# A change to a kernel

A Trainium2 kernel in raw Bass. Each change is traced through the code before it is run; then its result is given, and at the end why.

## The inputs

From the reference program:

~~~python
kernel_name = 'mk_gnn_ffn_d2_gnn_r8_4e0767'
~~~

The reference program's inputs, by name, type and shape:

~~~text
x: float32 [1250, 512]
src: int32 [20000]
dst: int32 [20000]
edge_attr_4: float32 [20000, 4]
edge_attr_8: float32 [20000, 8]
edge_weight: float32 [20000]
L0_gnn_weight: float32 [512, 512]
L0_gnn_bias: float32 [512]
L0_ffn_ln1_g: float32 [512]
L0_ffn_ln1_b: float32 [512]
L0_ffn_wq: float32 [512, 512]
L0_ffn_wk: float32 [512, 512]
L0_ffn_wv: float32 [512, 512]
L0_ffn_wo: float32 [512, 512]
L0_ffn_ln2_g: float32 [512]
L0_ffn_ln2_b: float32 [512]
L0_ffn_wr: float32 [512, 64]
L0_ffn_w1: float32 [64, 512, 256]
L0_ffn_b1: float32 [64, 256]
L0_ffn_w2: float32 [64, 256, 512]
L0_ffn_b2: float32 [64, 512]
L1_gnn_W_up0: float32 [128, 128]
L1_gnn_W_up1: float32 [128, 128]
L1_gnn_W_mlp1: float32 [8, 64]
L1_gnn_W_mlp2: float32 [64, 64]
L1_gnn_W_mlp3: float32 [64, 64]
L1_gnn_W_mlp4: float32 [64, 512]
L1_gnn_W_out0: float32 [256, 128]
L1_gnn_W_out1: float32 [256, 128]
L1_ffn_router_w1: float32 [128, 512]
L1_ffn_router_b1: float32 [128]
L1_ffn_router_w2: float32 [8, 128]
L1_ffn_router_b2: float32 [8]
L1_ffn_norm_s_w: float32 [512]
L1_ffn_norm_s_b: float32 [512]
L1_ffn_norm_t_w: float32 [512]
L1_ffn_norm_t_b: float32 [512]
L1_ffn_sp_in_w: float32 [4, 1536, 512]
L1_ffn_sp_in_b: float32 [4, 1536]
L1_ffn_sp_out_w: float32 [4, 512, 512]
L1_ffn_sp_out_b: float32 [4, 512]
L1_ffn_tq_w: float32 [4, 512, 512]
L1_ffn_tq_b: float32 [4, 512]
L1_ffn_tk_w: float32 [4, 512, 512]
L1_ffn_tk_b: float32 [4, 512]
L1_ffn_tv_w: float32 [4, 512, 512]
L1_ffn_tv_b: float32 [4, 512]
L1_ffn_tp_w: float32 [4, 512, 512]
L1_ffn_tp_b: float32 [4, 512]
L1_ffn_cross_in_w: float32 [1536, 512]
L1_ffn_cross_in_b: float32 [1536]
L1_ffn_cross_out_w: float32 [512, 512]
L1_ffn_cross_out_b: float32 [512]
L1_ffn_norm_mlp_w: float32 [512]
L1_ffn_norm_mlp_b: float32 [512]
L1_ffn_mlp_w1: float32 [2048, 512]
L1_ffn_mlp_b1: float32 [2048]
L1_ffn_mlp_w2: float32 [512, 2048]
L1_ffn_mlp_b2: float32 [512]
~~~

## The kernel

This version passes the check below. Parts that the changes do not touch are left out, as marked.

~~~python
from contextlib import ExitStack, contextmanager
import numpy as np
import concourse.bass as bass
from concourse import mybir
F32 = mybir.dt.float32
BF16 = mybir.dt.bfloat16
I32 = mybir.dt.int32
U32 = mybir.dt.uint32
ALU = mybir.AluOpType
ACT = mybir.ActivationFunctionType
AX = mybir.AxisListType.X
N = 1250
D = 512
TN = 125
NT = N // TN
DC = D // 128
E = 20000
# ... lines 18 to 25 stand in the diff
EXPERTS = 64
CAP = 2 * (N * 2 // EXPERTS)
CAPW = 96
FF = 256
MLP = 4 * D
EPS = 1e-5
SILU_GAIN = 1.679177
COLS = [slice(0, 512), slice(512, 1024), slice(1024, N)]
PCOL = {}
# ... lines 35 to 38 left out
    PCOL[_n] = slice(_at, _at + _w)
# ... lines 40 to 44 left out
def stage(nc, *names):
    sems = [nc.alloc_semaphore(f"{n}_{nc.next_id()}") for n in names]
    with nc.Block() as block:
        yield (block, *sems)
    nc.clear_and_free_semaphores(sems)
    nc.all_engine_barrier()
class Chain:
    def __init__(self, eng, sem):
        self.eng, self.sem, self.n = eng, sem, 0
    def mark(self, ins):
        self.n += 1
        ins.then_inc(self.sem, 1)
    def step(self, ins):
        self.mark(ins)
        self.eng.wait_ge(self.sem, self.n)
    def join(self):
        self.eng.wait_ge(self.sem, self.n)
# ... lines 62 to 66 left out
        def _(sp):
            sp.dma_start(c.pcol[:, :], c.pcol_d).then_inc(loaded, 16)
            sp.wait_ge(loaded, 16)
# ... lines 70 to 90 left out
def normalize(nc, c, src, first_out=None, last_out=None, double=False, targets=(), column=None):
    column = column or (lambda k: slice(128 * k, 128 * k + 128))
    with ExitStack() as ctx:
        sb = lambda name, shape, dt=F32: ctx.enter_context(nc.sbuf_tensor(f"{name}_{nc.next_id()}", shape, dt))
# ... lines 95 to 100 left out
        ps = ctx.enter_context(nc.psum_tensor(f"ln_ps_{nc.next_id()}", [128, 4, 512], F32))
# ... lines 102 to 180 left out
        sb = lambda name, shape, dt=F32: ctx.enter_context(nc.sbuf_tensor(f"{name}_{nc.next_id()}", shape, dt))
# ... lines 182 to 184 left out
        bias = sb("pt_bias", [TN, width]) if bias_d is not None else None
        ps = ctx.enter_context(nc.psum_tensor(f"pt_ps_{nc.next_id()}", [128, 4, 512], F32))
# ... lines 187 to 241 left out
        sb = lambda name, shape, dt=F32: ctx.enter_context(nc.sbuf_tensor(f"{name}_{nc.next_id()}", shape, dt))
        w = sb("pf_w", [128, DC, 128 * nout])
        bias = sb("pf_bias", [128, nout])
        ps = ctx.enter_context(nc.psum_tensor(f"pf_ps_{nc.next_id()}", [128, 6, 512], F32))
# ... lines 246 to 248 left out
            def _(sp):
                e = sp.value_load(pick, min_val=0, max_val=3) if pick is not None else None
                sp.dma_start(w[:, :, :], w_d(e)).then_inc(weights, 16)
                sp.dma_start(bias[:, :], bias_d(e)).then_inc(weights, 16)
                sp.wait_ge(weights, 32)
# ... lines 254 to 278 left out
                def _(act):
                    act.wait_ge(weights, 32)
                    for u, (o, s) in enumerate(units):
                        act.wait_ge(summed, u + 1)
                        act.activation(dst_t[:, o, s], ps[:, u % 6, 0:s.stop - s.start], func,
                                       bias=bias[:, o:o + 1]).then_inc(done, 1)
# ... lines 285 to 288 left out
        sb = lambda name, shape, dt=F32: ctx.enter_context(nc.sbuf_tensor(f"{name}_{nc.next_id()}", shape, dt))
# ... lines 290 to 337 left out
                def _(dve):
                    for b in (bq, bk, bv):
                        dve.memset(b[:, :], 0.0).then_inc(zeroed, 1)
                    dve.wait_ge(zeroed, 3)
            @block.sync
            def _(sp):
                e = sp.value_load(pick, min_val=0, max_val=3) if pick is not None else None
                load_pair(sp, e, 0, loaded)
            @block.gpsimd
            def _(pool):
                scale_q(pool, loaded, scaled)
# ... lines 349 to 366 left out
                def _(pool):
                    scale_q(pool, loaded, scaled)
# ... lines 369 to 526 left out
def sort_edges(nc, c, key_d, other_d, w_d, a4_d, a8_d, table_d, tile_base):
    with ExitStack() as ctx:
        sb = lambda name, shape, dt=F32: ctx.enter_context(nc.sbuf_tensor(f"{name}_{nc.next_id()}", shape, dt))
# ... lines 530 to 543 left out
        count = sb("so_count", [128, NT])
# ... lines 545 to 549 left out
        slot = sb("so_slot", [TN, EC])
# ... lines 551 to 554 left out
        ps = ctx.enter_context(nc.psum_tensor(f"so_ps_{nc.next_id()}", [128, 8, 512], F32))
# ... lines 556 to 558 left out
        with stage(nc, "loaded", "own", "zeroed", "hot", "counted", "placed", "filled", "sent") as (
# ... lines 560 to 639 left out
            def _(pool):
                pool.wait_ge(placed, 1)
                pool.wait_ge(filled, 16)
                for t in range(EC):
                    pool.indirect_dma_start(table_d, bass.IndirectOffsetOnAxis(ap=slot_i[:, t:t + 1], axis=0),
                                            rows[:, t, :], None).then_inc(sent, 16)
                pool.wait_ge(sent, 16 * EC)
def graph_sum0(nc, c, table_d, tile_base, support_d, x_d, bias_d, out_d):
    with ExitStack() as ctx:
# ... lines 649 to 657 stand in the diff
            def _(sp):
                sp.dma_start(acc[:, :, :], tiles_of(x_d)).then_inc(loaded, 16)
                sp.dma_start(bias[:, :], bias_d.to_broadcast((TN, D))).then_inc(loaded, 16)
            @block.vector
            def _(dve):
                dve.wait_ge(loaded, 32)
                for i in range(NT):
# ... lines 665 to 706 stand in the diff
                sp.dma_start(tiles_of(out_d), acc[:, :, :]).then_inc(stored, 16)
                sp.wait_ge(stored, 16)
def route_tokens(nc, c, xn_t, wr_d, b2_d, slot_tok, y_row, gate, moe_bias_d):
    with ExitStack() as ctx:
        sb = lambda name, shape, dt=F32: ctx.enter_context(nc.sbuf_tensor(f"{name}_{nc.next_id()}", shape, dt))
        wr = sb("rt_w", [128, DC, EXPERTS])
# ... lines 713 to 719 left out
        hot = sb("rt_hot", [TN, 2, NT, EXPERTS], BF16)
        both = sb("rt_both", [TN, NT, EXPERTS], BF16)
        before = sb("rt_before", [TN, NT, EXPERTS])
# ... lines 723 to 730 left out
        ps = ctx.enter_context(nc.psum_tensor(f"rt_ps_{nc.next_id()}", [128, 8, 512], F32))
        with stage(nc, "loaded", "own", "logits", "shifted", "exps", "hot_ready", "ranked", "named_ready", "tokens",
# ... lines 733 to 736 left out
            def _(sp):
                sp.dma_start(wr[:, :, :], wr_d).then_inc(loaded, 16)
                sp.dma_start(b2[:, :], b2_d).then_inc(loaded, 16)
                sp.wait_ge(kept, NT)
                sp.dma_start(tiles_of(moe_bias_d), yb[:, :, :]).then_inc(stored, 16)
                sp.wait_ge(stored, 16)
            @block.tensor
            def _(pe):
# ... lines 745 to 751 left out
                for i in range(NT):
                    dst = ps[0:TN, 2 + i // 8, EXPERTS * (i % 8):EXPERTS * (i % 8) + EXPERTS]
# ... lines 754 to 780 left out
            def _(dve):
# ... lines 782 to 835 left out
                for i in range(NT):
                    own.mark(dve.tensor_scalar(spread[:, i, :], c.iota[0:TN, 0:EXPERTS], expert[:, 0, i:i + 1],
                                               gate[:, 0, i:i + 1], ALU.is_equal, ALU.mult))
                    own.mark(dve.tensor_scalar(mine[:, i, :], c.iota[0:TN, 0:EXPERTS], expert[:, 1, i:i + 1],
                                               gate[:, 1, i:i + 1], ALU.is_equal, ALU.mult))
                own.join()
                dve.tensor_tensor(spread[:, :, :], spread[:, :, :], mine[:, :, :], ALU.add).then_inc(spread_ready, 1)
# ... lines 843 to 866 stand in the diff
                dve.tensor_copy(ids[:, :], slot_tok[:, :]).then_inc(ready, 1)
                dve.memset(x_t[:, :, :, :], 0.0).then_inc(ready, 1)
# ... lines 869 to 933 stand in the diff
                            if e >= 2:
                                act.wait_ge(h_sum, e - 1)
                            for k in range(DC):
                                ins = act.activation(x_t[:, e % 2, k, 0:CAP], pt[:, e % 2, 128 * k:128 * k + CAP], ACT.Identity,
                                                     bias=c.pcol[:, PCOL["ln2_b"]][:, k:k + 1],
                                                     scale=c.pcol[:, PCOL["ln2_g"]][:, k:k + 1])
                            ins.then_inc(xt_ready, 1)
                        if e >= 1:
                            f = e - 1
# ... lines 943 to 978 stand in the diff
        ids = sb("cb_ids", [TN, 2, NT], I32)
        got = sb("cb_got", [TN, 2, NT, D])
        acc = sb("cb_acc", [TN, NT, D])
        part = sb("cb_part", [TN, 2, NT, D])
        rows = y_d.rearrange("e s d -> (e s) d")
        with stage(nc, "ready", "loaded", "loaded1", "got0", "got1", "own", "stored") as (
                block, ready, loaded, loaded1, got0, got1, own_s, stored):
            @block.sync
            def _(sp):
                sp.dma_start(acc[:, :, :], tiles_of(parts[0])).then_inc(loaded, 16)
# ... lines 989 to 1017 left out
def edge_mlp(nc, c, table_d, w_d, h_d):
    HG = GE // 2
    W = HG * TE
    HW = W // 2
    with ExitStack() as ctx:
        sb = lambda name, shape, dt=F32: ctx.enter_context(nc.sbuf_tensor(f"{name}_{nc.next_id()}", shape, dt))
        edges = sb("em_edges", [128, NS, ROW])
        attr = sb("em_attr", [128, NS, 8])
        w1 = sb("em_w1", [GE * 8, HG, 128])
# ... lines 1027 to 1029 left out
        ps = ctx.enter_context(nc.psum_tensor(f"em_ps_{nc.next_id()}", [128, 8, 512], F32))
        with stage(nc, "zeroed", "loaded", "wts", "packed") as (block, zeroed, loaded, wts, packed):
            @block.vector
            def _(dve):
                dve.memset(w1[:, :, :], 0.0).then_inc(zeroed, 1)
                dve.memset(w23[:, :, :], 0.0).then_inc(zeroed, 1)
                dve.wait_ge(loaded, 16)
                dve.tensor_copy(attr[:, :, :], edges[:, :, 8:16]).then_inc(packed, 1)
                dve.wait_ge(packed, 1)
# ... lines 1039 to 1049 left out
        with stage(nc, "turned", "copied", "s1", "s2", "s3", "a1", "a2", "a3", "st0", "st1") as (
# ... lines 1051 to 1053 left out
            def _(pe):
                for g in range(GROUPS + 3):
# ... lines 1056 to 1060 left out
                    for layer in range(3):
# ... lines 1062 to 1070 left out
                        for half in range(2):
                            dst = ps[:, 2 * layer + half, :]
# ... lines 1073 to 1083 left out
            def _(dve):
                for g in range(GROUPS):
                    dve.wait_ge(turned, g + 1)
                    if g >= 2:
                        dve.wait_ge(s1, 2 * (g - 1))
                    dve.tensor_copy(a_t[:, g % 2, :], ps[0:GE * 8, 6 + g % 2, 0:TE]).then_inc(copied, 1)
            @block.scalar
            def _(act):
                for g in range(GROUPS + 3):
                    for layer in range(3):
# ... lines 1094 to 1101 left out
                        for half in range(2):
                            act.wait_ge(s[layer], 2 * t + half + 1)
                            act.activation(h[:, layer, t % 2, half * HW:(half + 1) * HW],
                                           ps[:, 2 * layer + half, 0:HW], ACT.Silu,
                                           scale=(8 ** -0.5, SILU_GAIN / 8, SILU_GAIN / 8)[layer]).then_inc(a[layer], 1)
            @block.sync
            def _(sp):
                for g in range(GROUPS):
                    sp.wait_ge(a3, 2 * (g + 1))
                    sp.dma_start(h_d[g, :, :], h[:, 2, g % 2, :]).then_inc(st[g % 2], 16)
                for x in st:
                    sp.wait_ge(x, 16 * GROUPS // 2)
def up_project(nc, c, x_t, up_d, out_d):
    with ExitStack() as ctx:
        sb = lambda name, shape, dt=F32: ctx.enter_context(nc.sbuf_tensor(f"{name}_{nc.next_id()}", shape, dt))
        up = sb("up_w", [128, 2, 128])
        y = sb("up_y", [TN, NT, D])
        ps = ctx.enter_context(nc.psum_tensor(f"up_ps_{nc.next_id()}", [128, 4, 512], F32))
        with stage(nc, "loaded", "summed", "copied", "stored") as (block, loaded, summed, copied, stored):
            @block.sync
            def _(sp):
                for n in range(2):
                    sp.dma_start(up[:, n, :], up_d[n]).then_inc(loaded, 16)
                sp.wait_ge(copied, NT)
                sp.dma_start(tiles_of(out_d), y[:, :, :]).then_inc(stored, 16)
                sp.wait_ge(stored, 16)
# ... lines 1128 to 1138 left out
            def _(act):
                for i in range(NT):
                    act.wait_ge(summed, i + 1)
                    act.activation(y[:, i, :], ps[0:TN, i % 4, :], ACT.Copy, scale=128 ** -0.5).then_inc(copied, 1)
def graph_sum1(nc, c, table_d, tile_base, nodes_d, h_d, w4_d, out0_d, out1_d, x_d, out_d):
    HG = GE // 2
    with ExitStack() as ctx:
        sb = lambda name, shape, dt=F32: ctx.enter_context(nc.sbuf_tensor(f"{name}_{nc.next_id()}", shape, dt))
        acc = sb("g1_acc", [TN, NT, 2 * D])
        w4 = sb("g1_w4", [128, 2, D])
# ... lines 1149 to 1161 stand in the diff
                @block.vector
                def _(dve):
                    dve.memset(acc[:, :, :], 0.0).then_inc(own_s, 1)
                    dve.memset(w4[:, :, :], 0.0).then_inc(own_s, 1)
                    dve.wait_ge(own_s, 2)
                @block.sync
                def _(sp):
                    for n in range(2):
                        sp.dma_start(wo[:, 0, n, :], out0_d[128 * n:128 * n + 128, :]).then_inc(loaded, 16)
                        sp.dma_start(wo[:, 1, n, :], out1_d[128 * n:128 * n + 128, :]).then_inc(loaded, 16)
                    sp.wait_ge(own_s, 2)
                    sp.dma_start(w4[0:64, 0, :], w4_d).then_inc(loaded, 16)
# ... lines 1174 to 1274 stand in the diff
        po = ctx.enter_context(nc.psum_tensor(f"g1_po_{nc.next_id()}", [128, 2, 512], F32))
        gain = SILU_GAIN / 8 / 16 / 10
        with stage(nc, "loaded", "turned", "copied", "summed", "added", "stored") as (
                block, loaded, turned, copied, summed, added, stored):
            @block.sync
            def _(sp):
                sp.dma_start(x[:, :, :], tiles_of(x_d)).then_inc(loaded, 16)
                for i in range(NT):
                    sp.wait_ge(added, i + 1)
                    sp.dma_start(tiles_of(out_d)[:, i, :], x[:, i, :]).then_inc(stored, 16)
                sp.wait_ge(stored, 16 * NT)
            @block.tensor
            def _(pe):
                for i in range(NT):
                    if i >= 2:
                        pe.wait_ge(copied, i - 1)
                    for k in range(8):
                        ins = pe.transpose(p8[:, 2 * (i % 2) + k // 4, TN * (k % 4):TN * (k % 4) + TN],
                                           acc[:, i, 128 * k:128 * k + 128], c.ident[0:TN, 0:TN])
                    ins.then_inc(turned, 1)
# ... lines 1295 to 1301 stand in the diff
                    ins.then_inc(summed, 1)
            @block.scalar
            def _(act):
                for i in range(NT):
                    act.wait_ge(turned, i + 1)
                    if i >= 2:
# ... lines 1308 to 1314 stand in the diff
                dve.wait_ge(loaded, 16)
                for i in range(NT):
                    dve.wait_ge(summed, i + 1)
                    dve.tensor_tensor(x[:, i, 0:128], x[:, i, 0:128], po[0:TN, i % 2, 0:128], ALU.add)
                    xm = x[:, i, 128:512].rearrange("p (v m) -> p m v", m=3)
                    dve.tensor_tensor(xm, xm, po[0:TN, i % 2, 128:512].rearrange("p (m v) -> p m v", m=3),
                                      ALU.add).then_inc(added, 1)
def pick_experts(nc, c, x_d, w1_d, w2_d, b2_d, picked):
    with ExitStack() as ctx:
        sb = lambda name, shape, dt=F32: ctx.enter_context(nc.sbuf_tensor(f"{name}_{nc.next_id()}", shape, dt))
        x = sb("ro_x", [TN, NT, D])
        w1 = sb("ro_w1", [128, DC, 128])
        w2 = sb("ro_w2", [128, 8])
# ... lines 1328 to 1334 left out
        ps = ctx.enter_context(nc.psum_tensor(f"ro_ps_{nc.next_id()}", [128, 3, 512], F32))
# ... lines 1336 to 1338 left out
            def _(sp):
                sp.dma_start(x[:, :, :], tiles_of(x_d)).then_inc(loaded, 16)
                sp.dma_start(w1[:, :, :], w1_d).then_inc(loaded, 16)
                sp.dma_start(w2[:, :], w2_d).then_inc(loaded, 16)
                sp.dma_start(b2[:, :], b2_d).then_inc(loaded, 16)
# ... lines 1344 to 1358 left out
            def _(act):
                act.wait_ge(h_sum, 1)
                act.activation(hid[:, :], ps[:, 1, 0:1], ACT.Gelu, bias=c.pcol[:, PCOL["rt_b1"]]).then_inc(h_ready, 1)
                act.wait_ge(shifted, 1)
                act.activation(row[:, 1, :], row[:, 0, :], ACT.Exp).then_inc(exps, 1)
# ... lines 1364 to 1387 left out
def program(nc, a, out, debug=None):
    dram = lambda name, shape, dt=F32: nc.dram_tensor(name, shape, dt, kind="Internal").ap()
# ... lines 1390 to 1393 left out
        sb = lambda name, shape, dt=F32: ctx.enter_context(nc.sbuf_tensor(name, shape, dt))
        c.pcol_d = a["pcol"]
        c.pcol = sb("pcol", [128, NPCOL])
# ... lines 1397 to 1403 left out
        c.iota = sb("iota", [128, 256])
# ... lines 1405 to 1408 left out
        col = lambda n: c.pcol[:, PCOL[n]]
# ... lines 1410 to 1434 left out
        h_d = dram("h_edges", [GROUPS, 128, GE // 2 * TE])
# ... lines 1436 to 1516 left out
~~~

## The check

Each version is built for the chip and then run in the instruction-level simulator with its race detector on. The run must end, and the outputs must be finite and agree with the reference within bounds. A version can fail by a data race, a semaphore race, a deadlock, NaN or inf, wrong values, a read of memory that it has not written, or a refusal by the build. The simulator fills memory that was never written with NaN and refuses most reads of bytes that still belong to an earlier tile.

## Change 1, to the kernel above

~~~diff
--- before.py
+++ after.py
@@ -18,8 +18,12 @@
 EC = E // TN
 TE = 128
 GE = 14
+GL = 3 * GE
 GROUPS = -(-((E + NT * (TE - 1)) // TE) // GE)
+assert GROUPS % 3 == 0
 NS = GE * GROUPS
+TURNS = NS // GL
+RING = 8
 ROW = 16
 HEADS = 8
 HD = D // HEADS
@@ -649,9 +653,9 @@
         sb = lambda name, shape, dt=F32: ctx.enter_context(nc.sbuf_tensor(f"{name}_{nc.next_id()}", shape, dt))
         acc = sb("g0_acc", [TN, NT, D])
         bias = sb("g0_bias", [TN, D])
-        edges = sb("g0_edges", [128, GE, ROW])
-        got = sb("g0_got", [128, GE, D])
-        hot = sb("g0_hot", [128, GE, TN])
+        edges = sb("g0_edges", [128, GL, ROW])
+        got = sb("g0_got", [128, RING, D])
+        hot = sb("g0_hot", [128, GL, TN])
         ps = ctx.enter_context(nc.psum_tensor(f"g0_ps_{nc.next_id()}", [128, 4, 512], F32))
         with stage(nc, "loaded", "own") as (block, loaded, own_s):
             @block.sync
@@ -665,42 +669,48 @@
                     dve.tensor_tensor(acc[:, i, :], acc[:, i, :], bias[:, :], ALU.add).then_inc(own_s, 1)
                 dve.wait_ge(own_s, NT)
         table = table_d.rearrange("(p t) c -> p t c", p=128)
-        with nc.Fori(0, GROUPS) as g:
-            with stage(nc, "loaded", "hot_ready", "summed", "added", *(f"got{i}" for i in range(GE))) as (
+        with nc.Fori(0, TURNS) as g:
+            with stage(nc, "loaded", "hot_ready", "summed", "added", *(f"got{i}" for i in range(RING))) as (
                     block, loaded, hot_ready, summed, added, *got_s):
                 @block.sync
                 def _(sp):
-                    sp.dma_start(edges[:, :, :], table[:, bass.ds(g * GE, GE), :]).then_inc(loaded, 16)
+                    sp.dma_start(edges[:, :, :], table[:, bass.ds(g * GL, GL), :]).then_inc(loaded, 16)
                     sp.wait_ge(loaded, 16)
                 @block.gpsimd
                 def _(pool):
                     pool.wait_ge(loaded, 16)
                     ids = edges[:, :, :].bitcast(I32)
-                    for i in range(GE):
-                        pool.indirect_dma_start(got[:, i, :], None, support_d,
-                                                bass.IndirectOffsetOnAxis(ap=ids[:, i, 0:1], axis=0)).then_inc(got_s[i], 16)
+                    for i in range(GL):
+                        if i >= RING:
+                            pool.wait_ge(summed, i - RING + 1)
+                        pool.indirect_dma_start(got[:, i % RING, :], None, support_d,
+                                                bass.IndirectOffsetOnAxis(ap=ids[:, i, 0:1], axis=0))\
+                            .then_inc(got_s[i % RING], 16)
                 @block.vector
                 def _(dve):
                     dve.wait_ge(loaded, 16)
-                    for i in range(GE):
-                        dve.tensor_scalar(hot[:, i, :], c.iota[:, 0:TN], edges[:, i, 1:2], edges[:, i, 2:3],
-                                          ALU.is_equal, ALU.mult).then_inc(hot_ready, 1)
-                    for i in range(GE):
-                        at = dve.value_load(tile_base[0:1, bass.ds(g * GE + i, 1)], min_val=0, max_val=NT - 1)
-                        dve.wait_ge(summed, i + 1)
-                        if i:
-                            dve.wait_ge(added, i)
-                        dst = acc[:, bass.ds(at, 1), :].rearrange("p a b -> p (a b)")
-                        dve.tensor_tensor(dst, dst, ps[0:TN, i % 4, :], ALU.add).then_inc(added, 1)
-                    dve.wait_ge(added, GE)
+                    for i in range(GL + 4):
+                        if i < GL:
+                            dve.tensor_scalar(hot[:, i, :], c.iota[:, 0:TN], edges[:, i, 1:2], edges[:, i, 2:3],
+                                              ALU.is_equal, ALU.mult).then_inc(hot_ready, 1)
+                        if i >= 4:
+                            t = i - 4
+                            at = dve.value_load(tile_base[0:1, bass.ds(g * GL + t, 1)], min_val=0, max_val=NT - 1)
+                            dve.wait_ge(summed, t + 1)
+                            if t:
+                                dve.wait_ge(added, t)
+                            dst = acc[:, bass.ds(at, 1), :].rearrange("p a b -> p (a b)")
+                            dve.tensor_tensor(dst, dst, ps[0:TN, t % 4, :], ALU.add).then_inc(added, 1)
+                    dve.wait_ge(added, GL)
                 @block.tensor
                 def _(pe):
-                    for i in range(GE):
+                    for i in range(GL):
                         pe.wait_ge(hot_ready, i + 1)
-                        pe.wait_ge(got_s[i], 16)
+                        pe.wait_ge(got_s[i % RING], 16 * (i // RING + 1))
                         if i >= 4:
                             pe.wait_ge(added, i - 3)
-                        pe.matmul(ps[0:TN, i % 4, :], hot[:, i, :], got[:, i, :], start=True, stop=True).then_inc(summed, 1)
+                        pe.matmul(ps[0:TN, i % 4, :], hot[:, i, :], got[:, i % RING, :], start=True, stop=True)\
+                            .then_inc(summed, 1)
         with stage(nc, "stored") as (block, stored):
             @block.sync
             def _(sp):
@@ -843,24 +853,27 @@
                 dve.wait_ge(tokens, 1)
                 own.step(dve.tensor_copy(slot_tok[:, :], ps[0:CAP, 4, 0:EXPERTS]))
 def run_experts(nc, c, z_d, slot_tok, w1_d, w2_d, y_d):
-    HALF = 4
-    TURN = 2 * HALF
+    TURN, SLOTS, XS = 16, 8, 4
+    MC = FF // 128
     with ExitStack() as ctx:
         sb = lambda name, shape, dt=F32: ctx.enter_context(nc.sbuf_tensor(f"{name}_{nc.next_id()}", shape, dt))
-        w1 = sb("mo_w1", [128, 2, HALF, DC, FF])
-        w2 = sb("mo_w2", [128, 2, HALF, FF // 128, D])
+        w1 = sb("mo_w1", [128, SLOTS, DC, FF])
+        w2 = sb("mo_w2", [128, SLOTS, MC, D])
         ids = sb("mo_ids", [CAP, EXPERTS], I32)
         ids_now = sb("mo_idsnow", [CAP, TURN], I32)
-        b1_now = sb("mo_b1", [128, TURN * FF // 128])
-        x = sb("mo_x", [CAP, TURN, D])
+        b1_now = sb("mo_b1", [128, TURN * MC])
+        x = sb("mo_x", [CAP, XS, D])
         x_t = sb("mo_xt", [128, 2, DC, CAPW])
-        h_t = sb("mo_ht", [128, 2, FF // 128, CAPW])
+        h_t = sb("mo_ht", [128, 2, MC, CAPW])
         y = sb("mo_y", [CAP, 2, D])
         pt = ctx.enter_context(nc.psum_tensor(f"mo_pt_{nc.next_id()}", [128, 2, 512], F32))
         ph = ctx.enter_context(nc.psum_tensor(f"mo_ph_{nc.next_id()}", [128, 2, 512], F32))
         py = ctx.enter_context(nc.psum_tensor(f"mo_py_{nc.next_id()}", [128, 2, 512], F32))
         w1_v = w1_d.rearrange("e (k p) f -> p e k f", p=128)
         w2_v = w2_d.rearrange("e (k p) f -> p e k f", p=128)
+        def load_expert(sp, slot, e, sem):
+            for dst, src in ((w1, w1_v), (w2, w2_v)):
+                sp.dma_start(dst[:, slot, :, :], src[:, bass.ds(e, 1), :, :].rearrange("p e k f -> p (e k) f")).then_inc(sem, 16)
         with stage(nc, "ready", "loaded") as (block, ready, loaded):
             @block.vector
             def _(dve):
@@ -869,65 +882,75 @@
                 dve.wait_ge(ready, 2)
             @block.sync
             def _(sp):
-                load_one(sp, w1[:, 0], w1_v, 0, HALF, loaded)
-                load_one(sp, w2[:, 0], w2_v, 0, HALF, loaded)
-                sp.wait_ge(loaded, 16 * 2 * HALF)
+                for e in range(SLOTS):
+                    load_expert(sp, e, e, loaded)
+                sp.wait_ge(loaded, 32 * SLOTS)
         def turn(g, last):
-            with stage(nc, "ids_ready", "first_done", "half1", "half0", "turned", "xt_ready", "h_sum", "h_ready",
-                       "y_sum", "y_ready", "y0", "y1", *(f"got{i}" for i in range(TURN))) as (
-                    block, ids_ready, first_done, half1, half0, turned, xt_ready, h_sum, h_ready, y_sum, y_ready,
-                    y0, y1, *got_s):
-                stores = (y0, y1)
+            with stage(nc, "now_ready", "turned", "xt_ready", "h_sum", "h_ready", "y_sum", "y_ready", "y0", "y1",
+                       *(f"x{i}" for i in range(XS)), *(f"w{i}" for i in range(SLOTS))) as (
+                    block, now_ready, turned, xt_ready, h_sum, h_ready, y_sum, y_ready, y0, y1, *more):
+                stores, x_in, w_in = (y0, y1), more[:XS], more[XS:]
+                loads = TURN - SLOTS if last else TURN
                 @block.sync
                 def _(sp):
-                    load_one(sp, w1[:, 1], w1_v, g * TURN + HALF, HALF, half1)
-                    load_one(sp, w2[:, 1], w2_v, g * TURN + HALF, HALF, half1)
-                    if not last:
-                        sp.wait_ge(first_done, 1)
-                        load_one(sp, w1[:, 0], w1_v, g * TURN + TURN, HALF, half0)
-                        load_one(sp, w2[:, 0], w2_v, g * TURN + TURN, HALF, half0)
-                        sp.wait_ge(half0, 32 * HALF)
+                    for e in range(loads):
+                        sp.wait_ge(y_sum, e + 1)
+                        load_expert(sp, e % SLOTS, g * TURN + (e + SLOTS), w_in[e % SLOTS])
+                    for s in range(SLOTS):
+                        sp.wait_ge(w_in[s], 32 * (loads // SLOTS))
                 @block.gpsimd
                 def _(pool):
-                    pool.wait_ge(ids_ready, 1)
-                    for e in range(TURN):
-                        pool.indirect_dma_start(x[:, e, :], None, z_d,
-                                                bass.IndirectOffsetOnAxis(ap=ids_now[:, e:e + 1], axis=0)).then_inc(got_s[e], 16)
+                    pool.wait_ge(now_ready, 1)
+                    for e in range(TURN + XS):
+                        if e < TURN:
+                            if e >= XS:
+                                pool.wait_ge(turned, e - XS + 1)
+                            pool.indirect_dma_start(x[:, e % XS, :], None, z_d,
+                                                    bass.IndirectOffsetOnAxis(ap=ids_now[:, e:e + 1], axis=0))\
+                                .then_inc(x_in[e % XS], 16)
+                        if e >= XS:
+                            f = e - XS
+                            pool.wait_ge(y_ready, f + 1)
+                            pool.dma_start(y_d[bass.ds(g * TURN + f, 1), :, :].rearrange("e s d -> (e s) d"),
+                                           y[:, f % 2, :]).then_inc(stores[f % 2], 16)
+                    for s in stores:
+                        pool.wait_ge(s, 16 * TURN // 2)
                 @block.tensor
                 def _(pe):
-                    for e in range(TURN + 1):
+                    for e in range(TURN + 2):
                         if e < TURN:
-                            pe.wait_ge(got_s[e], 16)
+                            pe.wait_ge(x_in[e % XS], 16 * (e // XS + 1))
                             if e >= 2:
                                 pe.wait_ge(xt_ready, e - 1)
                             for k in range(DC):
-                                ins = pe.transpose(pt[:, e % 2, 128 * k:128 * k + CAP], x[:, e, 128 * k:128 * k + 128],
+                                ins = pe.transpose(pt[:, e % 2, 128 * k:128 * k + CAP], x[:, e % XS, 128 * k:128 * k + 128],
                                                    c.ident[0:CAP, 0:CAP])
                             ins.then_inc(turned, 1)
-                        if e >= 1:
+                        if 1 <= e <= TURN:
                             f = e - 1
-                            if f == HALF:
-                                pe.wait_ge(half1, 32 * HALF)
+                            if f >= SLOTS:
+                                pe.wait_ge(w_in[f % SLOTS], 32 * (f // SLOTS))
                             pe.wait_ge(xt_ready, f + 1)
                             if f >= 2:
                                 pe.wait_ge(h_ready, f - 1)
-                            for m in range(FF // 128):
+                            for m in range(MC):
                                 for k in range(DC):
                                     ins = pe.matmul(ph[:, f % 2, 128 * m:128 * m + CAPW],
-                                                    w1[:, f // HALF, f % HALF, k, 128 * m:128 * m + 128],
+                                                    w1[:, f % SLOTS, k, 128 * m:128 * m + 128],
                                                     x_t[:, f % 2, k, :], start=(k == 0), stop=(k == DC - 1))
                             ins.then_inc(h_sum, 1)
+                        if e >= 2:
+                            f = e - 2
                             pe.wait_ge(h_ready, f + 1)
                             if f >= 2:
                                 pe.wait_ge(y_ready, f - 1)
-                            for m in range(FF // 128):
+                            for m in range(MC):
                                 ins = pe.matmul(py[0:CAP, f % 2, :], h_t[:, f % 2, m, 0:CAP],
-                                                w2[:, f // HALF, f % HALF, m, :], start=(m == 0), stop=(m == FF // 128 - 1))
+                                                w2[:, f % SLOTS, m, :], start=(m == 0), stop=(m == MC - 1))
                             ins.then_inc(y_sum, 1)
-                    pe.wait_ge(y_sum, HALF)
                 @block.scalar
                 def _(act):
-                    act.wait_ge(ids_ready, 2)
+                    act.wait_ge(now_ready, 2)
                     for e in range(TURN + 1):
                         if e < TURN:
                             act.wait_ge(turned, e + 1)
@@ -943,36 +966,23 @@
                             act.wait_ge(h_sum, f + 1)
                             if f >= 2:
                                 act.wait_ge(y_sum, f - 1)
-                            for m in range(FF // 128):
+                            for m in range(MC):
                                 ins = act.activation(h_t[:, f % 2, m, :], ph[:, f % 2, 128 * m:128 * m + CAPW],
-                                                     ACT.Gelu_apprx_tanh, bias=b1_now[:, 2 * f + m:2 * f + m + 1])
+                                                     ACT.Gelu_apprx_tanh, bias=b1_now[:, MC * f + m:MC * f + m + 1])
                             ins.then_inc(h_ready, 1)
                 @block.vector
                 def _(dve):
-                    dve.tensor_copy(ids_now[:, :], ids[:, bass.ds(g * TURN, TURN)]).then_inc(ids_ready, 1)
-                    dve.tensor_copy(b1_now[:, :], c.pcol[:, PCOL["moe_b1"]][:, bass.ds(g * (TURN * 2), TURN * 2)])\
-                        .then_inc(ids_ready, 1)
+                    dve.tensor_copy(ids_now[:, :], ids[:, bass.ds(g * TURN, TURN)]).then_inc(now_ready, 1)
+                    dve.tensor_copy(b1_now[:, :], c.pcol[:, PCOL["moe_b1"]][:, bass.ds(g * (TURN * MC), TURN * MC)])\
+                        .then_inc(now_ready, 1)
                     for f in range(TURN):
                         dve.wait_ge(y_sum, f + 1)
-                        if f == HALF - 1:
-                            dve.engine_nop().then_inc(first_done, 1)
                         if f >= 2:
                             dve.wait_ge(stores[f % 2], 16 * (f // 2))
                         dve.tensor_copy(y[:, f % 2, :], py[0:CAP, f % 2, :]).then_inc(y_ready, 1)
-                @block.gpsimd
-                def _(pool):
-                    for f in range(TURN):
-                        pool.wait_ge(y_ready, f + 1)
-                        pool.dma_start(y_d[bass.ds(g * TURN + f, 1), :, :].rearrange("e s d -> (e s) d"),
-                                       y[:, f % 2, :]).then_inc(stores[f % 2], 16)
-                    for s in stores:
-                        pool.wait_ge(s, 16 * TURN // 2)
         with nc.Fori(0, EXPERTS // TURN - 1) as g:
             turn(g, False)
         turn(EXPERTS // TURN - 1, True)
-def load_one(sp, dst, src, first, count, sem):
-    for e in range(count):
-        sp.dma_start(dst[:, e, :, :], src[:, bass.ds(first + e, 1), :, :].rearrange("p e k f -> p (e k) f")).then_inc(sem, 16)
 def combine_experts(nc, c, y_d, y_row, gate, parts, out_d):
     with ExitStack() as ctx:
         sb = lambda name, shape, dt=F32: ctx.enter_context(nc.sbuf_tensor(f"{name}_{nc.next_id()}", shape, dt))
@@ -1149,13 +1159,14 @@
         wo = sb("g1_wo", [128, 2, 2, 128])
         with ExitStack() as inner:
             sb2 = lambda name, shape, dt=F32: inner.enter_context(nc.sbuf_tensor(f"{name}_{nc.next_id()}", shape, dt))
-            edges = sb2("g1_edges", [128, GE, ROW])
-            h = sb2("g1_h", [128, HG * TE])
-            got = sb2("g1_got", [128, GE, D])
-            hot = sb2("g1_hot", [128, GE, TN])
-            both = sb2("g1_w2s0", [128, 2, 128])
+            edges = sb2("g1_edges", [128, GL, ROW])
+            h = sb2("g1_h", [128, GL // GE, HG * TE])
+            got = sb2("g1_got", [128, RING, D])
+            hot = sb2("g1_hot", [128, 3, 2, TN])
+            w = sb2("g1_w", [128, 2, D])
             dot = sb2("g1_dot", [128, 2, 128])
-            msg = sb2("g1_msg", [128, 2, 2 * D])
+            both = sb2("g1_both", [128, 3, 128])
+            msg = sb2("g1_msg", [128, 3, 2 * D])
             pw = inner.enter_context(nc.psum_tensor(f"g1_pw_{nc.next_id()}", [128, 2, 512], F32))
             pm = inner.enter_context(nc.psum_tensor(f"g1_pm_{nc.next_id()}", [128, 4, 512], F32))
             with stage(nc, "loaded", "own") as (block, loaded, own_s):
@@ -1174,101 +1185,135 @@
                     sp.dma_start(w4[64:128, 1, :], w4_d).then_inc(loaded, 16)
                     sp.wait_ge(loaded, 96)
             table = table_d.rearrange("(p t) c -> p t c", p=128)
-            with nc.Fori(0, GROUPS) as g:
-                with stage(nc, "loaded", "h_in", "hot_ready", "weighed", "bp_ready", "dp_ready", "w_used", "msg_v",
-                           "msg_a", "own", "summed", "added", *(f"got{i}" for i in range(GE))) as (
-                        block, loaded, h_in, hot_ready, weighed, bp_ready, dp_ready, w_used, msg_v, msg_a, own_s,
-                        summed, added, *got_s):
+            with nc.Fori(0, TURNS) as g:
+                with stage(nc, "loaded", "h_in", "hot_ready", "weighed", "w_copied", "bp_ready", "dp_ready", "msg_v",
+                           "msg_a", "msg_p", "own", "summed", "added", *(f"got{i}" for i in range(RING))) as (
+                        block, loaded, h_in, hot_ready, weighed, w_copied, bp_ready, dp_ready, msg_v, msg_a, msg_p,
+                        own_s, summed, added, *got_s):
+                    def got_wait(eng, i):
+                        eng.wait_ge(got_s[i % RING], 16 * (i // RING + 1))
                     @block.sync
                     def _(sp):
-                        sp.dma_start(edges[:, :, :], table[:, bass.ds(g * GE, GE), :]).then_inc(loaded, 16)
-                        sp.dma_start(h[:, :], h_d[bass.ds(g, 1), :, :].rearrange("g p n -> (g p) n")).then_inc(h_in, 16)
+                        sp.dma_start(edges[:, :, :], table[:, bass.ds(g * GL, GL), :]).then_inc(loaded, 16)
+                        sp.dma_start(h[:, :, :], h_d[bass.ds(g * (GL // GE), GL // GE), :, :]
+                                     .rearrange("g p n -> p g n")).then_inc(h_in, 16)
                         sp.wait_ge(loaded, 16)
                         sp.wait_ge(h_in, 16)
                     @block.gpsimd
                     def _(pool):
                         pool.wait_ge(loaded, 16)
                         ids = edges[:, :, :].bitcast(I32)
-                        for i in range(GE):
-                            pool.indirect_dma_start(got[:, i, :], None, nodes_d,
-                                                    bass.IndirectOffsetOnAxis(ap=ids[:, i, 0:1], axis=0)).then_inc(got_s[i], 16)
-                        for i in range(GE):
-                            pool.tensor_scalar(hot[:, i, :], c.iota[:, 0:TN], edges[:, i, 1:2], None,
-                                               ALU.is_equal).then_inc(hot_ready, 1)
+                        for i in range(GL + RING - 2):
+                            if i < GL:
+                                if i >= RING:
+                                    pool.wait_ge(msg_v, i - RING + 1)
+                                    pool.wait_ge(msg_p, i - RING + 1)
+                                pool.indirect_dma_start(got[:, i % RING, :], None, nodes_d,
+                                                        bass.IndirectOffsetOnAxis(ap=ids[:, i, 0:1], axis=0))\
+                                    .then_inc(got_s[i % RING], 16)
+                            if i >= RING - 2:
+                                t = i - RING + 2
+                                if t >= 3:
+                                    pool.wait_ge(summed, t - 2)
+                                pool.tensor_scalar(hot[:, t % 3, 0, :], c.iota[:, 0:TN], edges[:, t, 1:2],
+                                                   edges[:, t, 4:5], ALU.is_equal, ALU.mult).then_inc(hot_ready, 1)
+                                pool.tensor_scalar(hot[:, t % 3, 1, :], c.iota[:, 0:TN], edges[:, t, 1:2], None,
+                                                   ALU.is_equal).then_inc(hot_ready, 1)
+                                pool.wait_ge(w_copied, t + 1)
+                                got_wait(pool, t)
+                                pool.tensor_tensor(
+                                    msg[:, t % 3, 128:512].rearrange("p (m u) -> p m u", m=3),
+                                    w[:, t % 2, 256:384].unsqueeze(1).to_broadcast((128, 3, 128)),
+                                    got[:, t % RING, 128:512].rearrange("p (m u) -> p m u", m=3),
+                                    ALU.mult).then_inc(msg_p, 1)
                     @block.tensor
                     def _(pe):
                         pe.wait_ge(h_in, 16)
-                        for i in range(GE + 1):
-                            if i < GE:
+                        for i in range(GL + 2):
+                            if i < GL:
                                 if i >= 2:
-                                    pe.wait_ge(w_used, i - 1)
-                                col = TE * (i % HG)
-                                pe.matmul(pw[:, i % 2, :], h[:, col:col + TE], w4[:, i // HG, :],
+                                    pe.wait_ge(w_copied, i - 1)
+                                r = i % GE
+                                col = TE * (r % HG)
+                                pe.matmul(pw[:, i % 2, :], h[:, i // GE, col:col + TE], w4[:, r // HG, :],
                                           start=True, stop=True).then_inc(weighed, 1)
-                            if i >= 1:
-                                t = i - 1
-                                pe.wait_ge(hot_ready, t + 1)
+                            if i >= 2:
+                                t = i - 2
+                                pe.wait_ge(hot_ready, 2 * t + 2)
                                 pe.wait_ge(msg_v, t + 1)
                                 pe.wait_ge(msg_a, t + 1)
+                                pe.wait_ge(msg_p, t + 1)
                                 if t >= 2:
                                     pe.wait_ge(added, t - 1)
                                 for n in range(2):
-                                    ins = pe.matmul(pm[0:TN, 2 * (t % 2) + n, :], hot[:, t, :],
-                                                    msg[:, t % 2, 512 * n:512 * n + 512], start=True, stop=True)
+                                    ins = pe.matmul(pm[0:TN, 2 * (t % 2) + n, :], hot[:, t % 3, n, :],
+                                                    msg[:, t % 3, 512 * n:512 * n + 512], start=True, stop=True)
                                 ins.then_inc(summed, 1)
                     @block.scalar
                     def _(act):
                         act.wait_ge(loaded, 16)
-                        for i in range(GE):
-                            act.wait_ge(got_s[i], 16)
-                            if i >= 2:
-                                act.wait_ge(msg_v, i - 1)
-                                act.wait_ge(summed, i - 1)
-                            act.activation(dot[:, i % 2, :], got[:, i, 128:256], ACT.Copy,
-                                           scale=edges[:, i, 5:6]).then_inc(dp_ready, 1)
-                            act.wait_ge(bp_ready, i + 1)
-                            for m in range(3):
-                                ins = act.activation(msg[:, i % 2, 256 + 128 * m:384 + 128 * m], both[:, i % 2, :], ACT.Copy,
-                                                     scale=edges[:, i, 5 + m:6 + m])
-                            ins.then_inc(msg_a, 1)
+                        for i in range(GL + 1):
+                            if i < GL:
+                                act.wait_ge(weighed, i + 1)
+                                if i >= 2:
+                                    act.wait_ge(msg_v, i - 1)
+                                    act.wait_ge(msg_p, i - 1)
+                                act.activation(w[:, i % 2, :], pw[:, i % 2, :], ACT.Copy).then_inc(w_copied, 1)
+                                got_wait(act, i)
+                                act.activation(dot[:, i % 2, :], got[:, i % RING, 128:256], ACT.Copy,
+                                               scale=edges[:, i, 5:6]).then_inc(dp_ready, 1)
+                            if i >= 1:
+                                t = i - 1
+                                act.wait_ge(bp_ready, t + 1)
+                                if t >= 3:
+                                    act.wait_ge(summed, t - 2)
+                                for m in range(3):
+                                    ins = act.activation(msg[:, t % 3, 640 + 128 * m:768 + 128 * m], both[:, t % 3, :],
+                                                         ACT.Copy, scale=edges[:, t, 5 + m:6 + m])
+                                ins.then_inc(msg_a, 1)
                     @block.vector
                     def _(dve):
                         own = Chain(dve, own_s)
                         dve.wait_ge(loaded, 16)
-                        for i in range(GE + 1):
-                            if i < GE:
-                                s0 = got[:, i, 0:128]
-                                y0 = edges[:, i, 4:5]
-                                w = lambda n: pw[:, i % 2, 128 * n:128 * n + 128]
-                                dve.wait_ge(weighed, i + 1)
-                                dve.wait_ge(got_s[i], 16)
-                                if i >= 2:
-                                    dve.wait_ge(msg_a, i - 1)
-                                    dve.wait_ge(summed, i - 1)
-                                dve.tensor_tensor(both[:, i % 2, :], w(1), s0, ALU.mult).then_inc(bp_ready, 1)
-                                own.mark(dve.scalar_tensor_tensor(msg[:, i % 2, 0:128], w(0), y0, s0, ALU.mult, ALU.mult))
-                                dve.wait_ge(dp_ready, i + 1)
-                                own.step(dve.scalar_tensor_tensor(dot[:, i % 2, :], got[:, i, 256:384], edges[:, i, 6:7],
-                                                                  dot[:, i % 2, :], ALU.mult, ALU.add))
-                                own.mark(dve.scalar_tensor_tensor(
-                                    msg[:, i % 2, 640:1024].rearrange("p (m u) -> p m u", m=3),
-                                    w(2).unsqueeze(1).to_broadcast((128, 3, 128)), y0,
-                                    got[:, i, 128:512].rearrange("p (m u) -> p m u", m=3), ALU.mult, ALU.mult))
-                                own.step(dve.scalar_tensor_tensor(dot[:, i % 2, :], got[:, i, 384:512], edges[:, i, 7:8],
-                                                                  dot[:, i % 2, :], ALU.mult, ALU.add))
-                                own.step(dve.tensor_tensor(msg[:, i % 2, 128:256], w(3), dot[:, i % 2, :], ALU.mult))
-                                dve.engine_nop().then_inc(w_used, 1)
-                                dve.engine_nop().then_inc(msg_v, 1)
-                            if i >= 1:
-                                t = i - 1
-                                at = dve.value_load(tile_base[0:1, bass.ds(g * GE + t, 1)], min_val=0, max_val=NT - 1)
+                        def add(t, n):
+                            if n == 0:
                                 dve.wait_ge(summed, t + 1)
                                 if t:
                                     dve.wait_ge(added, t)
-                                dst = acc[:, bass.ds(at, 1), :].rearrange("p a b -> p (a b)")
-                                dve.tensor_tensor(dst, dst, pm[0:TN, 2 * (t % 2):2 * (t % 2) + 2, :]
-                                                  .rearrange("p a b -> p (a b)"), ALU.add).then_inc(added, 1)
-                        dve.wait_ge(added, GE)
+                            dst = acc[:, bass.ds(at[0], 1), 512 * n:512 * n + 512].rearrange("p a b -> p (a b)")
+                            ins = dve.tensor_tensor(dst, dst, pm[0:TN, 2 * (t % 2) + n, :], ALU.add)
+                            if n == 1:
+                                ins.then_inc(added, 1)
+                        at = [None]
+                        for i in range(GL + 3):
+                            t = i - 3
+                            if t >= 0:
+                                at[0] = dve.value_load(tile_base[0:1, bass.ds(g * GL + t, 1)], min_val=0, max_val=NT - 1)
+                            if i < GL:
+                                s0 = got[:, i % RING, 0:128]
+                                dve.wait_ge(w_copied, i + 1)
+                                got_wait(dve, i)
+                                if i >= 3:
+                                    dve.wait_ge(msg_a, i - 2)
+                                    dve.wait_ge(summed, i - 2)
+                                dve.tensor_tensor(both[:, i % 3, :], w[:, i % 2, 128:256], s0, ALU.mult).then_inc(bp_ready, 1)
+                                own.mark(dve.tensor_tensor(msg[:, i % 3, 0:128], w[:, i % 2, 0:128], s0, ALU.mult))
+                                dve.wait_ge(dp_ready, i + 1)
+                                own.mark(dve.scalar_tensor_tensor(dot[:, i % 2, :], got[:, i % RING, 256:384],
+                                                                  edges[:, i, 6:7], dot[:, i % 2, :], ALU.mult, ALU.add))
+                            if t >= 0:
+                                add(t, 0)
+                            if i < GL:
+                                own.join()
+                                own.mark(dve.scalar_tensor_tensor(dot[:, i % 2, :], got[:, i % RING, 384:512],
+                                                                  edges[:, i, 7:8], dot[:, i % 2, :], ALU.mult, ALU.add))
+                            if t >= 0:
+                                add(t, 1)
+                            if i < GL:
+                                own.join()
+                                dve.tensor_tensor(msg[:, i % 3, 512:640], w[:, i % 2, 384:512], dot[:, i % 2, :],
+                                                  ALU.mult).then_inc(msg_v, 1)
+                        dve.wait_ge(added, GL)
         acc_t = sb("g1_acct", [128, 2, 8, TN])
         x = sb("g1_x", [TN, NT, D])
         p8 = ctx.enter_context(nc.psum_tensor(f"g1_pt_{nc.next_id()}", [128, 4, 512], F32))
@@ -1295,7 +1340,7 @@
                     pe.wait_ge(copied, i + 1)
                     if i >= 2:
                         pe.wait_ge(added, i - 1)
-                    for o, (a, b) in enumerate(((0, 1), (2, 5), (3, 6), (4, 7))):
+                    for o, (a, b) in enumerate(((0, 4), (5, 1), (6, 2), (7, 3))):
                         for n, k in enumerate((a, b)):
                             ins = pe.matmul(po[0:TN, i % 2, 128 * o:128 * o + 128], acc_t[:, i % 2, k, :],
                                             wo[:, min(o, 1), n, :], start=(n == 0), stop=(n == 1))
@@ -1308,7 +1353,7 @@
                         act.wait_ge(summed, i - 1)
                     for k in range(8):
                         ins = act.activation(acc_t[:, i % 2, k, :], p8[:, 2 * (i % 2) + k // 4, TN * (k % 4):TN * (k % 4) + TN],
-                                             ACT.Copy, scale=gain * (3 ** -0.5 if k == 1 else 1.0))
+                                             ACT.Copy, scale=gain * (3 ** -0.5 if k == 4 else 1.0))
                     ins.then_inc(copied, 1)
             @block.vector
             def _(dve):
~~~

### Trace

1. Hunks in order.
 - Constants: `GL`, `TURNS`, `RING` and an assert on `GROUPS`.
 - `graph_sum0` buffers: `edges` and `hot` become 42 deep, `got` becomes an 8-slot ring.
 - `graph_sum0` loop: `Fori` runs `TURNS` times, eight `got` semaphores, hot building interleaved with adds four behind.
 - `run_experts` setup: turns of 16, `w1`/`w2` with 8 slots, `x` with 4 slots, `load_expert`.
 - `run_experts` turn: prefetch after `y_sum`, gathers and stores merged on one gpsimd stream, the second matmul two experts behind, `x_in` and `w_in` semaphores.
 - `load_one` removed.
 - `graph_sum1` buffers: `h` three groups, `got` ring of 8, `hot`, `both`, `msg` 3 deep, new SBUF `w`.
 - `graph_sum1` loop: all five engines rescheduled; part of the message moves to gpsimd; the columns of `msg` move.
 - Output pairing and the `3 ** -0.5` index change.

2. Constants. 20000 + 10·127 = 21270; 21270 // 128 = 166; ceil(166/14) = 12. 12 % 3 = 0, NS = 168, GL = 42, TURNS = 4. Four turns of 42 cover 0..167 of `table` and `tile_base`, the same range as 12 turns of 14. Closed.

3. `graph_sum0` space. `got` falls from 28672 to 16384 bytes, `hot` rises from 7000 to 21000, `edges` from 896 to 2688: net +3504 bytes beside a 20480-byte `acc`. Growth is small, and `run_experts` alone holds 65536 bytes of weights.

4. `graph_sum0` ring: can gather 8 land on slot 0 while matmul 0 reads it? Pool does `pool.wait_ge(summed, i - RING + 1)`, which is 1 at i=8, raised by matmul 0 itself. PE at i=8 waits `got_s[0] >= 32`; at i=41 it waits `got_s[1] >= 96`, six gathers (1, 9, 17, 25, 33, 41). The next gather on a semaphore is issued only after PE passed the preceding wait, so one DMA is in flight per semaphore, as the Trainium skill's DMA page asks. No different increments can meet the wait.

5. `graph_sum0` deadlock: DVE at i=4 writes hot 4, then waits `summed >= 1`; PE needed only hot 0 and got 0. PE at i=4 needs `hot_ready >= 5` (already marked) and `added >= 1` (this add). In the middle, i=20: DVE waits `summed >= 17`; PE i=16 wants hot_ready 17 and added 13, both earlier. Last trip i=45: t=41, summed 42. The tail `added >= 42` matches. PSUM bank t % 4 is rewritten only after `added`. Closed.

6. `run_experts` slots. Expert f of a turn uses slot f % 8. SP step e loads `g*TURN + (e + SLOTS)` into slot e % 8: e=0 gives this turn's expert 8 in slot 0; e=8 gives the next turn's expert 0 in slot 0. Last index: g=2, e=15 gives 55; in the last turn g=3, loads=8, e=7 gives 63. In bounds.
 PE for f=8 waits `w_in[0] >= 32`, both weight DMAs. Could e=8's loads fill that count? They wait `y_sum >= 9`, after PE passed that wait. SP's tail is 64, or 32 in the last turn; both match. Overwriting slot 0 needs `y_sum >= 1`, raised after expert 0's last read of both weights; the TensorE page says matmuls start and end in program order.

7. `run_experts` x, h, y buffers. Gather e into x slot e % 4 waits `turned >= e-3`, so transpose e-4 is done; PE waits 16·(e//4+1), 64 at e=15. Does the merged pool stream stall? At e=4 it issues gather 4, then waits `y_ready >= 1`, which needs PE trip 2 and x 2, gathered earlier. At e=10 it needs `y_ready >= 7`, PE trip 8 and x 8, gathered at e=8. Trips 16..19 only store.
 PE trip e: h matmul f=e-1 needs `xt_ready >= e` from ACT trip e-1; y matmul f=e-2 needs `h_ready >= e-1`, the second half of ACT trip e-1, which needs `h_sum >= e-1` and `y_sum >= e-3`, both from PE trip e-1 or earlier. ACT overwriting `h_t[f % 2]` waits `y_sum >= f-1`, so y matmul f-2 has read it. PE trip 17 ends y 15. `y` slots: DVE f waits stores 16·(f//2). Closed.

8. Turn bookkeeping: nine names then `*more` of 12 split 4 and 8. `b1_now` has 32 columns, index `MC*f+m` up to 31; `ids` column windows go up to 64. Pool and ACT wait for `now_ready` 1 and 2, incremented by DVE in order. Printed lines show no other caller of `load_one`.

9. `graph_sum1` space: inner tiles go from 50392 to 51768 bytes. Growth is small. PSUM shapes are unchanged, 6 banks.

10. `graph_sum1` ring. Gather 8 waits `msg_v >= 1` and `msg_p >= 1`. Readers of `got` are DVE, pool and ACT. Does ACT's dot read escape? DVE waits `dp_ready >= i+1` before the ops that lead to `msg_v`, so it is covered. DVE's `both` and `msg[0:128]` precede the `msg_v` instruction on DVE's strict FIFO, and the `own.join()` covers the marked ones. Every `got_wait` at i precedes its engine's contribution to `msg_v` or `msg_p`, so no semaphore race.

11. New `w`. ACT fills `w[:, i % 2]` from `pw` and raises `w_copied`; DVE and pool wait `i+1`, `t+1`. Refill at i waits `msg_v >= i-1` and `msg_p >= i-1`, so users of i-2 are done. Pool's operands `w`, `got`, `msg` are all SBUF, so GpSimd's lack of PSUM access is respected. The broadcast is a read of (128, 3, 128).

12. Three-deep buffers. `msg` slot t % 3: pool, ACT and DVE each wait `summed >= t-2` from t=3, so product t-3 is done. `hot` likewise. `both`: DVE waits `msg_a >= i-2`, ACT t=i-3 done. `dot`: ACT waits `msg_v >= i-1`; DVE's two accumulations are separated by `own.join()`. PE waits `hot_ready >= 2t+2` (two marks per t), plus `msg_v`, `msg_a`, `msg_p`.

13. Deadlock, trip i=10. DVE wants `w_copied` 11 (ACT 10, PE trip 10's first matmul), `msg_a` 8 and `summed` 8. `summed` 8 is PE trip 9, needing `msg_v` 8 (DVE 7), `msg_a` 8 (ACT trip 8, bp_ready 8 from DVE 7), `msg_p` 8 (pool t=7, summed 5, w_copied 8), `added` 6 (DVE trip 8). ACT trip 10 needs `msg_v` 9 (DVE 8), `msg_p` 9 (pool t=8). Pool gather 14 needs `msg_v` 7. All point backwards. Ends: pool 48 trips reaches t=41, PE 44, ACT 43, DVE 45 reach t=41. Closed.

14. Adds: `add(t, 0)` waits `summed` and `added >= t`; the second half follows in order. PE rewrites the bank pair for t only at `added >= t-1`, raised by the second half of t-2. `at[0]` is loaded once per t and used for both halves. The loads rise from 14 to 42 per body; builder register handling is not printed.

15. Values. Old chunks: 0 = w0·y0·s0, 1 = w3·dot, 2..4 = w1·s0·y1, 5..7 = w2·y0·got. New: 0 and 1..3 with y0 moved into `hot[..., 0, :]`, 4 = w3·dot, 5..7 = both. Pairs (0,1),(2,5),(3,6),(4,7) become (0,4),(5,1),(6,2),(7,3), and the `3 ** -0.5` moves from 1 to 4. Both agree. The `h` group i // 14 and `r` reproduce the old column and `w4` half.

16. No fault was found on any traced schedule. The riskiest new access is the ring refill of `got` in `graph_sum1`, closed by `pool.wait_ge(msg_v, i - RING + 1)` with `pool.wait_ge(msg_p, i - RING + 1)`. The remaining doubt is resource use by the longer unrolled bodies. The forecast is a pass.

Verdict before the run: it passes the check (chance of passing: 88 in 100).

### Result

The version passed the check.

## Why change 1 passed

A near version failed with a data race:

~~~text
RaceCondition: Single-core race (core 0)
READ(g1_got_8690) without proper synchronization with prior op WRITE(g1_got_8690) that updates got0_8772 to 16, but this READ only waited on got0_8772 >= 0 since its last clear or decrement (314 increments before that are not counted). The prior op is SDMA packets on SWDGE queue 0 (qPoolDynamic) engines 0,1,2,3,4,5,6,7,8,9,10,11,12,13,14,15 (#636 on engine 0).
[cut]
~~~

From that version to this one:

~~~diff
--- before.py
+++ after.py
@@ -1221,4 +1221,5 @@
                                                    ALU.is_equal).then_inc(hot_ready, 1)
                                 pool.wait_ge(w_copied, t + 1)
+                                got_wait(pool, t)
                                 pool.tensor_tensor(
                                     msg[:, t % 3, 128:512].rearrange("p (m u) -> p m u", m=3),
~~~

The easiest place to break is the new reader of `got` in `graph_sum1`: `pool.tensor_tensor(... got[:, t % RING, 128:512] ..., ALU.mult).then_inc(msg_p, 1)`. Pool itself issued the gather, but issuing an indirect DMA is not its completion. The line that orders them is `got_wait(pool, t)`, that is `eng.wait_ge(got_s[i % RING], 16 * (i // RING + 1))`.

The near version differs only by lacking that line. Its message names a READ of `g1_got` against a gather's WRITE that brings `got0` to 16, with the read having waited only on `got0 >= 0`. The likely pair is pool's multiply at t=0 and the gather into slot 0. The other two readers, ACT's `dot` and DVE's `s0`, have their own `got_wait`.

The wait left in the near version, `pool.wait_ge(w_copied, t + 1)`, does not help. ACT raises `w_copied` before its `got_wait(act, i)`, so it says nothing of the gather. The rule comes from the message and from the Trainium skill's DMA page: a DMA's data has landed only at the full semaphore count.

The refill side holds too: gather i waits `msg_v` and `msg_p` at `i - RING + 1`, and every reader of the slot feeds one of them.

On a chip. No chip run of this version is shown, and a pass in the simulator leaves that open.

The trace in hindsight. The forecast was right. Step 10 decided it: it notes that every engine's `got_wait` precedes its contribution to `msg_v` or `msg_p`, which covers the pool read that the near version left open. It did not single out that wait, and step 16 named the refill of the ring as riskiest, the opposite direction of the same slot.

Recounted: 12 groups, `NS` = 168, 4 turns, inner tiles 50392 to 51768 bytes, and the `graph_sum0` net of +3504 all stand. 

Step 14 left register use by the 42 loads open; the pass settles that for the build. Step 8 rested on printed lines for callers of `load_one`; the pass settles that as well.

To carry over. When a compute instruction moves to the engine that issues the gather of its operand, check that this engine also waits for the gather's full semaphore count, since a wait on another engine's copy may be raised before the gather lands.
